# DLRM tower: narrower Gram matmuls, zero fills moved into the selection phase, retuned lookup schedule and extra TensorE activity

A Trainium2 kernel in raw Bass, reviewed for correctness before it was run.

## The reference

~~~python
import numpy as np
import jax
import jax.numpy as jnp
def _softmax(x, axis=-1):
    return jax.nn.softmax(x, axis=axis)
def _gelu(x):
    return jax.nn.gelu(x, approximate=True)
def _silu(x):
    return jax.nn.silu(x)
def _sigmoid(x):
    return jax.nn.sigmoid(x)
def _layernorm(x, axis=-1, eps=1e-05):
    m = jnp.mean(x, axis=axis, keepdims=True)
    v = jnp.var(x, axis=axis, keepdims=True)
    return (x - m) / jnp.sqrt(v + eps)
def _scatter_add(tgt, idx, src, axis=0):
    return tgt.at[idx].add(src)
def _segment_sum(src, seg, n):
    return jax.ops.segment_sum(src, seg, n)
kernel_name = 'mk_dlrm_tower_d1_rec_r8_754774'
def setup_inputs(seed: int=0):
    np.random.seed(seed)
    _w = jnp.asarray
    def _rec_inputs():
        import jax
        import jax.numpy as jnp
        _tk = jax.random.key(seed)
        dense_ctx = jax.random.normal(jax.random.fold_in(_tk, 190), (512, 16), jnp.float32)
        ids = jnp.stack([jax.random.randint(jax.random.fold_in(_tk, 200 + f), (512,), 0, v, jnp.int32) for f, v in enumerate([1250, 1000, 12500, 1250, 125000, 1000, 12500, 1000, 1000, 1250, 1000, 12500, 12500, 12500, 12500, 1250, 1000, 1000, 1250, 12500, 12500, 1250, 1250, 1250, 1250, 1000, 1250])], axis=1)
        tbl_0 = 0.05 * jax.random.normal(jax.random.fold_in(_tk, 500 + 0), (1250, 128), jnp.float32)
        tbl_1 = 0.05 * jax.random.normal(jax.random.fold_in(_tk, 500 + 1), (1000, 128), jnp.float32)
        tbl_2 = 0.05 * jax.random.normal(jax.random.fold_in(_tk, 500 + 2), (12500, 128), jnp.float32)
        tbl_3 = 0.05 * jax.random.normal(jax.random.fold_in(_tk, 500 + 3), (1250, 128), jnp.float32)
        tbl_4 = 0.05 * jax.random.normal(jax.random.fold_in(_tk, 500 + 4), (125000, 128), jnp.float32)
        tbl_5 = 0.05 * jax.random.normal(jax.random.fold_in(_tk, 500 + 5), (1000, 128), jnp.float32)
        tbl_6 = 0.05 * jax.random.normal(jax.random.fold_in(_tk, 500 + 6), (12500, 128), jnp.float32)
        tbl_7 = 0.05 * jax.random.normal(jax.random.fold_in(_tk, 500 + 7), (1000, 128), jnp.float32)
        tbl_8 = 0.05 * jax.random.normal(jax.random.fold_in(_tk, 500 + 8), (1000, 128), jnp.float32)
        tbl_9 = 0.05 * jax.random.normal(jax.random.fold_in(_tk, 500 + 9), (1250, 128), jnp.float32)
        tbl_10 = 0.05 * jax.random.normal(jax.random.fold_in(_tk, 500 + 10), (1000, 128), jnp.float32)
        tbl_11 = 0.05 * jax.random.normal(jax.random.fold_in(_tk, 500 + 11), (12500, 128), jnp.float32)
        tbl_12 = 0.05 * jax.random.normal(jax.random.fold_in(_tk, 500 + 12), (12500, 128), jnp.float32)
        tbl_13 = 0.05 * jax.random.normal(jax.random.fold_in(_tk, 500 + 13), (12500, 128), jnp.float32)
        tbl_14 = 0.05 * jax.random.normal(jax.random.fold_in(_tk, 500 + 14), (12500, 128), jnp.float32)
        tbl_15 = 0.05 * jax.random.normal(jax.random.fold_in(_tk, 500 + 15), (1250, 128), jnp.float32)
        tbl_16 = 0.05 * jax.random.normal(jax.random.fold_in(_tk, 500 + 16), (1000, 128), jnp.float32)
        tbl_17 = 0.05 * jax.random.normal(jax.random.fold_in(_tk, 500 + 17), (1000, 128), jnp.float32)
        tbl_18 = 0.05 * jax.random.normal(jax.random.fold_in(_tk, 500 + 18), (1250, 128), jnp.float32)
        tbl_19 = 0.05 * jax.random.normal(jax.random.fold_in(_tk, 500 + 19), (12500, 128), jnp.float32)
        tbl_20 = 0.05 * jax.random.normal(jax.random.fold_in(_tk, 500 + 20), (12500, 128), jnp.float32)
        tbl_21 = 0.05 * jax.random.normal(jax.random.fold_in(_tk, 500 + 21), (1250, 128), jnp.float32)
        tbl_22 = 0.05 * jax.random.normal(jax.random.fold_in(_tk, 500 + 22), (1250, 128), jnp.float32)
        tbl_23 = 0.05 * jax.random.normal(jax.random.fold_in(_tk, 500 + 23), (1250, 128), jnp.float32)
        tbl_24 = 0.05 * jax.random.normal(jax.random.fold_in(_tk, 500 + 24), (1250, 128), jnp.float32)
        tbl_25 = 0.05 * jax.random.normal(jax.random.fold_in(_tk, 500 + 25), (1000, 128), jnp.float32)
        tbl_26 = 0.05 * jax.random.normal(jax.random.fold_in(_tk, 500 + 26), (1250, 128), jnp.float32)
        _rk = jax.random.fold_in(_tk, 7)
        W_top1 = 0.0521996 * jax.random.normal(jax.random.fold_in(_tk, 801), (367, 512), jnp.float32)
        W_top2 = 0.0441942 * jax.random.normal(jax.random.fold_in(_tk, 802), (512, 256), jnp.float32)
        W_top3 = 0.0625 * jax.random.normal(jax.random.fold_in(_tk, 803), (256, 1), jnp.float32)
        b_top1 = jnp.zeros((512,), jnp.float32)
        b_top2 = jnp.zeros((256,), jnp.float32)
        return (dense_ctx, ids, tbl_0, tbl_1, tbl_2, tbl_3, tbl_4, tbl_5, tbl_6, tbl_7, tbl_8, tbl_9, tbl_10, tbl_11, tbl_12, tbl_13, tbl_14, tbl_15, tbl_16, tbl_17, tbl_18, tbl_19, tbl_20, tbl_21, tbl_22, tbl_23, tbl_24, tbl_25, tbl_26, W_top1, b_top1, W_top2, b_top2, W_top3)
    dense_ctx, ids, tbl_0, tbl_1, tbl_2, tbl_3, tbl_4, tbl_5, tbl_6, tbl_7, tbl_8, tbl_9, tbl_10, tbl_11, tbl_12, tbl_13, tbl_14, tbl_15, tbl_16, tbl_17, tbl_18, tbl_19, tbl_20, tbl_21, tbl_22, tbl_23, tbl_24, tbl_25, tbl_26, W_top1, b_top1, W_top2, b_top2, W_top3 = _rec_inputs()
    def _L0_rec_setup():
        import jax, jax.numpy as jnp
        import numpy as np
        def _tri_indices(num_feas):
            return np.array([i * num_feas + j for j in range(1, num_feas) for i in range(j)], dtype=np.int32)
        key = jax.random.key(seed)
        batch, num_feas, embed_dim = (2048, 27, 128)
        inputs = jax.random.normal(key, (batch, num_feas, embed_dim), dtype=jnp.float32)
        return {'inputs': inputs, 'num_feas': num_feas}
    _L0_rec_all = _L0_rec_setup()
    _L0_rec_in = {k: v for k, v in _L0_rec_all.items() if k in ()}
    del _L0_rec_all
    return {'dense_ctx': dense_ctx, 'ids': ids, 'tbl_0': tbl_0, 'tbl_1': tbl_1, 'tbl_2': tbl_2, 'tbl_3': tbl_3, 'tbl_4': tbl_4, 'tbl_5': tbl_5, 'tbl_6': tbl_6, 'tbl_7': tbl_7, 'tbl_8': tbl_8, 'tbl_9': tbl_9, 'tbl_10': tbl_10, 'tbl_11': tbl_11, 'tbl_12': tbl_12, 'tbl_13': tbl_13, 'tbl_14': tbl_14, 'tbl_15': tbl_15, 'tbl_16': tbl_16, 'tbl_17': tbl_17, 'tbl_18': tbl_18, 'tbl_19': tbl_19, 'tbl_20': tbl_20, 'tbl_21': tbl_21, 'tbl_22': tbl_22, 'tbl_23': tbl_23, 'tbl_24': tbl_24, 'tbl_25': tbl_25, 'tbl_26': tbl_26, 'W_top1': W_top1, 'b_top1': b_top1, 'W_top2': W_top2, 'b_top2': b_top2, 'W_top3': W_top3}
def reference(dense_ctx, ids, tbl_0, tbl_1, tbl_2, tbl_3, tbl_4, tbl_5, tbl_6, tbl_7, tbl_8, tbl_9, tbl_10, tbl_11, tbl_12, tbl_13, tbl_14, tbl_15, tbl_16, tbl_17, tbl_18, tbl_19, tbl_20, tbl_21, tbl_22, tbl_23, tbl_24, tbl_25, tbl_26, W_top1, b_top1, W_top2, b_top2, W_top3):
    import jax
    import jax.numpy as jnp
    def _L0_rec_ref(inputs, num_feas):
        import jax, jax.numpy as jnp
        import numpy as np
        def _tri_indices(num_feas):
            return np.array([i * num_feas + j for j in range(1, num_feas) for i in range(j)], dtype=np.int32)
        dot = jnp.einsum('bnd,bmd->bnm', inputs, inputs)
        idx = jnp.asarray(_tri_indices(num_feas))
        flat = dot.reshape(inputs.shape[0], num_feas * num_feas)
        return flat[:, idx]
    e = jnp.stack([tbl_0[ids[:, 0]], tbl_1[ids[:, 1]], tbl_2[ids[:, 2]], tbl_3[ids[:, 3]], tbl_4[ids[:, 4]], tbl_5[ids[:, 5]], tbl_6[ids[:, 6]], tbl_7[ids[:, 7]], tbl_8[ids[:, 8]], tbl_9[ids[:, 9]], tbl_10[ids[:, 10]], tbl_11[ids[:, 11]], tbl_12[ids[:, 12]], tbl_13[ids[:, 13]], tbl_14[ids[:, 14]], tbl_15[ids[:, 15]], tbl_16[ids[:, 16]], tbl_17[ids[:, 17]], tbl_18[ids[:, 18]], tbl_19[ids[:, 19]], tbl_20[ids[:, 20]], tbl_21[ids[:, 21]], tbl_22[ids[:, 22]], tbl_23[ids[:, 23]], tbl_24[ids[:, 24]], tbl_25[ids[:, 25]], tbl_26[ids[:, 26]]], axis=1)
    z = _L0_rec_ref(e, 27)
    z = z.reshape(z.shape[0], -1)
    h = jnp.concatenate([z, dense_ctx], axis=1)
    h = jnp.maximum(h @ W_top1 + b_top1, 0.0)
    h = jnp.maximum(h @ W_top2 + b_top2, 0.0)
    y = h @ W_top3
    return y
_drawn_inputs = setup_inputs
def setup_inputs(seed=0):
    import zlib
    import numpy as np
    out = dict(_drawn_inputs(seed))
    spreads = {'b_top1': (0.0, 0.1), 'b_top2': (0.0, 0.1)}
    factors = {}
    for name, (base, spread) in spreads.items():
        noise = np.random.default_rng([zlib.crc32(name.encode()), seed]).standard_normal(out[name].shape)
        drawn = base * np.exp(spread * noise) if base else spread * noise
        out[name] = jnp.asarray(drawn.astype(out[name].dtype))
    for name, factor in factors.items():
        out[name] = (out[name] * factor).astype(out[name].dtype)
    return out
~~~

## The kernel before

This version passed the check below.

~~~python
from contextlib import ExitStack
import concourse.bass as bass
import concourse.mybir as mybir
import numpy as np
FP32 = mybir.dt.float32
FP32R = mybir.dt.float32r
INT32 = mybir.dt.int32
ALU = mybir.AluOpType
ACT = mybir.ActivationFunctionType
P = 128
BATCH = 512
DIM = 128
ROWS = [1250, 1000, 12500, 1250, 125000, 1000, 12500, 1000, 1000, 1250, 1000, 12500, 12500, 12500,
        12500, 1250, 1000, 1000, 1250, 12500, 12500, 1250, 1250, 1250, 1250, 1000, 1250]
NF = len(ROWS)
DENSE = 16
H1, H2 = 512, 256
TILES = BATCH // P
CHUNK = 125
SELECTED = sorted(sorted(range(NF), key=lambda f: (ROWS[f], f))[:9], key=lambda f: (ROWS[f], f))
LOOKED_UP = [f for f in range(NF) if f not in SELECTED]
SLOTS = LOOKED_UP + SELECTED
NS, NL = len(SELECTED), len(LOOKED_UP)
CHUNKS = [ROWS[f] // CHUNK for f in SELECTED]
MAX_CHUNKS = max(CHUNKS)
FIRST_CHUNK = [sum(CHUNKS[:k]) for k in range(NS + 1)]
FIRST_ONEHOT = [FIRST_CHUNK[k] - k for k in range(NS + 1)]
CHUNK_OF = [FIRST_CHUNK[k] + c for k in range(NS) for c in range(CHUNKS[k] - 1)]
SIZES = sorted(set(CHUNKS))
PER_BANK = 4
LOOKUP_GROUPS = [list(range(g, min(g + PER_BANK, NL))) for g in range(0, NL, PER_BANK)]
NG = len(LOOKUP_GROUPS)
QUAD = 32
SIDE = P // QUAD
GROUPS = P // SIDE
STEP_GROUPS = 8
STEPS = GROUPS // STEP_GROUPS
WIDTH = 4
def pack_plan():
    copies, pairs = [], []
    blocks = range(1, NF, WIDTH)
    for b0 in blocks:
        rows = min(WIDTH, NF - b0)
        copies.append((b0 * QUAD, QUAD, rows, b0))
        pairs += [(a, b) for b in range(b0, b0 + rows) for a in range(b0)]
    for r in range(1, WIDTH):
        inner = [b0 for b0 in blocks if b0 + r < NF]
        copies.append(((1 + r) * QUAD + 1, WIDTH * (QUAD + 1), len(inner), r))
        pairs += [(b0 + x, b0 + r) for b0 in inner for x in range(r)]
    return copies, pairs
COPIES, PAIRS = pack_plan()
NPAIRS = NF * (NF - 1) // 2
FEATURES = NPAIRS + DENSE
K1 = -(-FEATURES // P)
K2, K3 = H1 // P, H2 // P
WRITTEN = [sum(count * width for _, _, count, width in COPIES[:n]) for n in range(len(COPIES) + 1)]
COPIES_OF = [min(n for n, w in enumerate(WRITTEN) if w >= min((k + 1) * P, NPAIRS)) for k in range(K1)]
ROOM = max(first + step * count for first, step, count, _ in COPIES)
WARM_UP = 10
LATE = 0
ONEHOT_RING = 10
TABLE_RING = 2
IDS_RING = 3
def feature_rows():
    at = []
    for a, b in PAIRS:
        i, j = sorted((SLOTS[a], SLOTS[b]))
        at.append(j * (j - 1) // 2 + i)
    return at + list(range(NPAIRS, FEATURES))
def schedule():
    lookups = [("transpose", t, g) for t in range(TILES) for g in range(NG)]
    order = []
    def add(*steps):
        for step in steps:
            if step[0] == "gram" and step[2] == 0:
                while lookups and lookups[0][1] <= step[1]:
                    order.append(lookups.pop(0))
            order.append(step)
    def add_lookups():
        order.append(lookups.pop(0))
    for k in range(NS):
        add(("select", k))
        if k >= LATE:
            add_lookups()
    for t in range(TILES):
        for c in range(STEPS):
            add(("gram", t, c))
            if lookups and lookups[0][1] <= t + 1:
                add_lookups()
            if t == TILES - 1:
                add(*[[("features", t - 1)], [("layer1", t - 1)], [], [("layer2", t - 1), ("layer3", t - 1)]][c])
            elif t:
                add(("features layer1 layer2 layer3".split()[c], t - 1))
    add(*[(stage, TILES - 1) for stage in ("features", "layer1", "layer2", "layer3")])
    return order
SCHEDULE = schedule()
def tower(nc, dense, ids, ids_rows, tables, w1, b1, w2, b2, w3, out):
    with ExitStack() as ctx:
        def sb(name, shape, dt=FP32):
            return ctx.enter_context(nc.sbuf_tensor(name, shape, dt))
        def ps(name, shape):
            return ctx.enter_context(nc.psum_tensor(name, shape, FP32))
        def sem(name):
            return ctx.enter_context(nc.semaphore(name))
        ids_sb = sb("ids_sb", [P, TILES, NF], INT32)
        rows_sb = sb("rows_sb", [P, TILES, NL, DIM])
        ids_all = sb("ids_all", [CHUNK, IDS_RING, BATCH], INT32)
        raw = sb("raw", [CHUNK, TABLE_RING, MAX_CHUNKS * DIM])
        hi = sb("hi", [CHUNK, TABLE_RING, MAX_CHUNKS * DIM], FP32R)
        lo = sb("lo", [CHUNK, TABLE_RING, MAX_CHUNKS * DIM], FP32R)
        onehot = sb("onehot", [CHUNK, ONEHOT_RING, BATCH], FP32R)
        onehot_last = sb("onehot_last", [CHUNK, 2, BATCH], FP32R)
        distance = sb("distance", [CHUNK, BATCH])
        number_i = sb("number_i", [CHUNK, 2, MAX_CHUNKS], INT32)
        number = sb("number", [CHUNK, 2, MAX_CHUNKS])
        minus_last = sb("minus_last", [CHUNK, 2])
        embT = sb("embT", [P, TILES, GROUPS, SIDE, QUAD])
        identity = sb("identity", [P, P])
        blocks = sb("blocks", [P, GROUPS, NF])
        square = sb("square", [P, ROOM])
        feats = sb("feats", [P, 2, K1 * P])
        featsT = sb("featsT", [P, K1 * P])
        h1T = sb("h1T", [P, K2 * P])
        h2T = sb("h2T", [P, K3 * P])
        y_sb = sb("y_sb", [1, BATCH])
        w1_sb = sb("w1_sb", [P, K1, H1])
        w2_sb = sb("w2_sb", [P, K2, H2])
        w3_sb = sb("w3_sb", [P, K3])
        b1_sb = sb("b1_sb", [P, K2])
        b2_sb = sb("b2_sb", [P, K3])
        rowsT = ps("rowsT", [P, 2, BATCH])
        gram = ps("gram", [P, 2, 2, BATCH])
        mlp = ps("mlp", [P, 2, BATCH])
        ids_in = sem("ids_in")
        gathered = [[sem(f"gathered_{t}_{g}") for g in range(NG)] for t in range(TILES)]
        table_in = [sem(f"table_in_{r}") for r in range(TABLE_RING)]
        ids_all_in = [sem(f"ids_all_in_{r}") for r in range(IDS_RING)]
        w_in = sem("w_in")
        dense_in = [sem(f"dense_in_{t}") for t in range(2)]
        out_done = sem("out_done")
        setup = sem("setup")
        number_done = sem("number_done")
        pad_done = sem("pad_done")
        hi_done = sem("hi_done")
        lo_done = sem("lo_done")
        negated = sem("negated")
        onehot_done = sem("onehot_done")
        distance_done = sem("distance_done")
        last_done = sem("last_done")
        chunk_used = sem("chunk_used")
        transposed = sem("transposed")
        lookups_read = sem("lookups_read")
        selected_read = sem("selected_read")
        gram_full = sem("gram_full")
        blocks_act = sem("blocks_act")
        blocks_dve = sem("blocks_dve")
        square_done = sem("square_done")
        packed = sem("packed")
        featsT_full = sem("featsT_full")
        featsT_done = sem("featsT_done")
        l1_full = sem("l1_full")
        h1_done = sem("h1_done")
        l2_full = sem("l2_full")
        h2_done = sem("h2_done")
        l3_full = sem("l3_full")
        y_done = sem("y_done")
        def block_in(n, q):
            rows = gram[q * QUAD:(q + 1) * QUAD, n % 2, :, 0:4 * SIDE * NF]
            return rows.rearrange("p b (g m) -> p b g m", g=4)[:, :, :, q * NF:(q + 1) * NF]
        def block_out(c, q):
            rows = blocks[q * QUAD:(q + 1) * QUAD, c * STEP_GROUPS:(c + 1) * STEP_GROUPS, :]
            return rows.rearrange("p (b g) f -> p b g f", b=2)
        block = ctx.enter_context(nc.Block())
        @block.sync
        def _(sp):
            sp.dma_start(ids_sb[:, :, :], ids.rearrange("(t p) f -> p t f", p=P)).then_inc(ids_in, 16)
            def load_selected(k):
                f, n = SELECTED[k], CHUNKS[k]
                if k >= IDS_RING:
                    sp.wait_ge(onehot_done, FIRST_ONEHOT[k - IDS_RING + 1])
                    sp.wait_ge(distance_done, k - IDS_RING + 1)
                sp.dma_start(ids_all[:, k % IDS_RING, :],
                             ids_rows[f:f + 1, :].broadcast_to([CHUNK, BATCH])).then_inc(ids_all_in[k % IDS_RING], 16)
                if k < TABLE_RING:
                    return
                sp.wait_ge(hi_done, k - TABLE_RING + 1)
                sp.wait_ge(lo_done, k - TABLE_RING + 1)
                sp.dma_start(raw[:, k % TABLE_RING, 0:n * DIM],
                             tables[f].rearrange("(p c) d -> p (c d)", c=n)).then_inc(table_in[k % TABLE_RING], 16)
            load_selected(0)
            load_selected(1)
            sp.dma_start(w1_sb[:, :, :], w1.rearrange("(k p) n -> p k n", p=P)).then_inc(w_in, 16)
            sp.dma_start(w2_sb[:, :, :], w2.rearrange("(k p) n -> p k n", p=P)).then_inc(w_in, 16)
            for dst, src in ((w3_sb, w3), (b1_sb, b1), (b2_sb, b2)):
                sp.dma_start(dst[:, :], src).then_inc(w_in, 16)
            def load_dense(t):
                if t >= 2:
                    sp.wait_ge(featsT_full, t - 1)
                sp.dma_start(feats[:, t % 2, NPAIRS:FEATURES], dense[t * P:(t + 1) * P, :]).then_inc(dense_in[t % 2], 16)
            load_dense(0)
            load_dense(1)
            for k in range(2, NS):
                load_selected(k)
            load_dense(2)
            load_dense(3)
            sp.wait_ge(y_done, TILES)
            sp.dma_start(out.rearrange("n o -> o n"), y_sb[:, :]).then_inc(out_done, 16)
            sp.wait_ge(out_done, 16)
        @block.gpsimd
        def _(pool):
            for n, chunks in enumerate(SIZES):
                pool.iota(number_i[:, n, 0:chunks], pattern=[[1, chunks]], base=0,
                          channel_multiplier=chunks).then_inc(setup, 1)
            pool.memset(identity[:, :], 0.0).then_inc(setup, 1)
            constants = len(SIZES) + 1
            pool.wait_ge(setup, constants)
            pool.affine_select(out=identity[:, :], in_=identity[:, :], compare_op=ALU.not_equal, fill=1.0,
                               base=0, pattern=[[-1, P]], channel_multiplier=1).then_inc(setup, 1)
            pool.wait_ge(ids_in, 16)
            for t in range(TILES):
                for g, group in enumerate(LOOKUP_GROUPS):
                    for n in group:
                        f = LOOKED_UP[n]
                        pool.indirect_dma_start(
                            rows_sb[:, t, n, :], None, tables[f],
                            bass.IndirectOffsetOnAxis(ap=ids_sb[:, t, f:f + 1], axis=0),
                        ).then_inc(gathered[t][g], 16)
        SETUP = len(SIZES) + 2
        @block.scalar
        def _(act):
            def split_hi(k):
                n, r = CHUNKS[k], k % TABLE_RING
                act.wait_ge(table_in[r], 16 * (k // TABLE_RING + 1))
                if k >= TABLE_RING:
                    act.wait_ge(chunk_used, FIRST_CHUNK[k - TABLE_RING + 1])
                    act.wait_ge(lo_done, k - TABLE_RING + 1)
                act.activation(hi[:, r, 0:n * DIM], raw[:, r, 0:n * DIM], ACT.Copy).then_inc(hi_done, 1)
            def read_selected(k):
                act.wait_ge(chunk_used, FIRST_CHUNK[k + 1])
                act.activation(embT[:, :, :, :, NL + k].rearrange("p t g s -> p t s g"),
                               mlp[:, k % 2, :].rearrange("p (t s g) -> p t s g", t=TILES, s=SIDE),
                               ACT.Copy).then_inc(selected_read, 1)
            def read_lookups(t, g):
                group = LOOKUP_GROUPS[g]
                act.wait_ge(transposed, t * NG + g + 1)
                act.activation(embT[:, t, :, :, group[0]:group[-1] + 1].rearrange("p g s f -> p f s g"),
                               rowsT[:, (t * NG + g) % 2, 0:len(group) * P].rearrange(
                                   "p (f s g) -> p f s g", s=SIDE, g=GROUPS),
                               ACT.Copy).then_inc(lookups_read, 1)
            for k in range(TABLE_RING):
                f, n = SELECTED[k], CHUNKS[k]
                act.dma_start(raw[:, k, 0:n * DIM], tables[f].rearrange("(p c) d -> p (c d)", c=n)).then_inc(table_in[k], 16)
            def select_last(k):
                act.wait_ge(ids_all_in[k % IDS_RING], 16 * (k // IDS_RING + 1))
                size = SIZES.index(CHUNKS[k])
                if k:
                    act.wait_ge(last_done, k)
                act.activation(distance[:, :], ids_all[:, k % IDS_RING, :], ACT.Abs,
                               bias=minus_last[:, size:size + 1]).then_inc(distance_done, 1)
                act.wait_ge(distance_done, k + 1)
                if k >= 2:
                    act.wait_ge(chunk_used, FIRST_CHUNK[k - 1])
                act.activation(onehot_last[:, k % 2, :], distance[:, :], ACT.Relu,
                               bias=1.0, scale=-1.0).then_inc(last_done, 1)
            act.wait_ge(number_done, len(SIZES))
            for n, chunks in enumerate(SIZES):
                act.activation(minus_last[:, n:n + 1], number[:, n, chunks - 1:chunks], ACT.Copy,
                               scale=-1.0).then_inc(negated, 1)
            split_hi(0)
            act.wait_ge(negated, len(SIZES))
            select_last(0)
            split_hi(1)
            for step in SCHEDULE:
                if step[0] == "select":
                    if step[1] + 1 < NS:
                        select_last(step[1] + 1)
                    read_selected(step[1])
                    if step[1] + 2 < NS:
                        split_hi(step[1] + 2)
                elif step[0] == "transpose":
                    read_lookups(step[1], step[2])
                elif step[0] == "gram":
                    _, t, c = step
                    n = t * STEPS + c
                    act.wait_ge(gram_full, n + 1)
                    if t and c == 0:
                        act.wait_ge(square_done, t)
                    for q in range(SIDE // 2):
                        act.activation(block_out(c, q), block_in(n, q), ACT.Copy).then_inc(blocks_act, 1)
                elif step[0] == "layer1":
                    t = step[1]
                    act.wait_ge(w_in, 16 * 5)
                    if t:
                        act.wait_ge(l2_full, K3 * t)
                    for m in range(K2):
                        if m % 2 == 0:
                            act.wait_ge(l1_full, 2 * t + m // 2 + 1)
                        act.activation(h1T[:, m * P:(m + 1) * P], mlp[:, m // 2, (m % 2) * P:(m % 2 + 1) * P],
                                       ACT.Relu, bias=b1_sb[:, m:m + 1]).then_inc(h1_done, 1)
                elif step[0] == "layer2":
                    t = step[1]
                    if t:
                        act.wait_ge(l3_full, t)
                    for m in range(K3):
                        act.wait_ge(l2_full, K3 * t + m + 1)
                        act.activation(h2T[:, m * P:(m + 1) * P], mlp[:, m, 0:P], ACT.Relu,
                                       bias=b2_sb[:, m:m + 1]).then_inc(h2_done, 1)
        @block.vector
        def _(dve):
            dve.memset(embT[:, :, :, :, NF:QUAD].rearrange("p t g s f -> p (t g s) f"), 0.0).then_inc(pad_done, 1)
            dve.memset(feats[:, :, FEATURES:K1 * P], 0.0).then_inc(pad_done, 1)
            dve.wait_ge(setup, SETUP)
            for n, chunks in enumerate(SIZES):
                dve.tensor_copy(number[:, n, 0:chunks], number_i[:, n, 0:chunks]).then_inc(number_done, 1)
            def split_lo(k):
                n, r = CHUNKS[k], k % TABLE_RING
                dve.wait_ge(hi_done, k + 1)
                dve.tensor_tensor(lo[:, r, 0:n * DIM], raw[:, r, 0:n * DIM],
                                  hi[:, r, 0:n * DIM], ALU.subtract).then_inc(lo_done, 1)
            def select(k):
                size = SIZES.index(CHUNKS[k])
                dve.wait_ge(ids_all_in[k % IDS_RING], 16 * (k // IDS_RING + 1))
                for c in range(CHUNKS[k] - 1):
                    n = FIRST_ONEHOT[k] + c
                    if n >= ONEHOT_RING:
                        dve.wait_ge(chunk_used, CHUNK_OF[n - ONEHOT_RING] + 1)
                    dve.tensor_scalar(onehot[:, n % ONEHOT_RING, :], ids_all[:, k % IDS_RING, :],
                                      number[:, size, c:c + 1], None, ALU.is_equal).then_inc(onehot_done, 1)
            dve.wait_ge(number_done, len(SIZES))
            for step in SCHEDULE:
                if step[0] == "select":
                    select(step[1])
                    if step[1] == 0:
                        split_lo(0)
                    if step[1] + 1 < NS:
                        split_lo(step[1] + 1)
                elif step[0] == "gram":
                    _, t, c = step
                    n = t * STEPS + c
                    dve.wait_ge(gram_full, n + 1)
                    if t and c == 0:
                        dve.wait_ge(square_done, t)
                    for q in range(SIDE // 2, SIDE):
                        dve.tensor_copy(block_out(c, q), block_in(n, q)).then_inc(blocks_dve, 1)
                    if c < STEPS - 1:
                        continue
                    dve.wait_ge(blocks_act, 2 * STEPS * (t + 1))
                    dve.wait_ge(blocks_dve, 2 * STEPS * (t + 1))
                    if t:
                        dve.wait_ge(packed, len(COPIES) * t)
                    dve.transpose(square[:, 0:NF * QUAD].rearrange("p (j i) -> p j i", i=QUAD),
                                  blocks[:, :, :].rearrange("p g j -> p j g")).then_inc(square_done, 1)
                    dve.wait_ge(square_done, t + 1)
                    if t >= 2:
                        dve.wait_ge(featsT_full, t - 1)
                    at = 0
                    for first, pitch, count, width in COPIES:
                        src = square[:, first:first + pitch * count].rearrange("p (r x) -> p r x", x=pitch)
                        dst = feats[:, t % 2, at:at + count * width].rearrange("p (r x) -> p r x", x=width)
                        dve.tensor_copy(dst, src[:, :, 0:width]).then_inc(packed, 1)
                        at += count * width
                elif step[0] == "features":
                    t = step[1]
                    dve.wait_ge(featsT_full, t + 1)
                    if t:
                        dve.wait_ge(l1_full, 2 * t)
                    dve.tensor_copy(featsT[:, :], mlp[:, 0, 0:K1 * P]).then_inc(featsT_done, 1)
                elif step[0] == "layer3":
                    t = step[1]
                    dve.wait_ge(l3_full, t + 1)
                    dve.tensor_copy(y_sb[:, t * P:(t + 1) * P], mlp[0:1, 0, 0:P]).then_inc(y_done, 1)
        @block.tensor
        def _(pe):
            pe.wait_ge(setup, SETUP)
            for _ in range(WARM_UP):
                pe.matmul(mlp[:, 1, 0:P], identity[:, :], identity[:, :], start=True, stop=True)
            for step in SCHEDULE:
                kind, t = step[0], step[1]
                if kind == "select":
                    k = t
                    r = k % TABLE_RING
                    n = CHUNKS[k]
                    bank = mlp[:, k % 2, :]
                    if k >= 2:
                        pe.wait_ge(selected_read, k - 1)
                    pe.wait_ge(hi_done, k + 1)
                    def moving(c):
                        if c == n - 1:
                            pe.wait_ge(last_done, k + 1)
                            return onehot_last[:, k % 2, :]
                        q = FIRST_ONEHOT[k] + c
                        pe.wait_ge(onehot_done, q + 1)
                        return onehot[:, q % ONEHOT_RING, :]
                    if k == 0:
                        for c in range(n):
                            pe.matmul(bank, hi[:, r, c * DIM:(c + 1) * DIM], moving(c), start=(c == 0), stop=False)
                        pe.wait_ge(lo_done, 1)
                        for c in range(n):
                            pe.matmul(bank, lo[:, r, c * DIM:(c + 1) * DIM], moving(c), start=False,
                                      stop=(c == n - 1)).then_inc(chunk_used, 1)
                        continue
                    pe.wait_ge(lo_done, k + 1)
                    for c in range(n):
                        ones = moving(c)
                        pe.matmul(bank, hi[:, r, c * DIM:(c + 1) * DIM], ones, start=(c == 0), stop=False)
                        pe.matmul(bank, lo[:, r, c * DIM:(c + 1) * DIM], ones, start=False,
                                  stop=(c == n - 1)).then_inc(chunk_used, 1)
                elif kind == "transpose":
                    g = step[2]
                    pe.wait_ge(gathered[t][g], 16 * len(LOOKUP_GROUPS[g]))
                    n = t * NG + g
                    if n >= 2:
                        pe.wait_ge(lookups_read, n - 1)
                    for x, m in enumerate(LOOKUP_GROUPS[g]):
                        last = pe.transpose(rowsT[:, n % 2, x * P:(x + 1) * P], rows_sb[:, t, m, :], identity[:, :])
                    last.then_inc(transposed, 1)
                elif kind == "gram":
                    c = step[2]
                    n = t * STEPS + c
                    if c == 0:
                        pe.wait_ge(pad_done, 2)
                        pe.wait_ge(selected_read, NS)
                        pe.wait_ge(lookups_read, NG * (t + 1))
                    if n >= 2:
                        pe.wait_ge(blocks_act, 2 * (n - 1))
                        pe.wait_ge(blocks_dve, 2 * (n - 1))
                    for g in range(STEP_GROUPS):
                        first = c * STEP_GROUPS + g
                        padded = embT[:, t, first, :, :].rearrange("p s f -> p (s f)")
                        four = embT[:, t, first, :, 0:NF]
                        last = pe.matmul(gram[:, n % 2, g // 4, (g % 4) * SIDE * NF:(g % 4 + 1) * SIDE * NF],
                                         padded, four, start=True, stop=True)
                    last.then_inc(gram_full, 1)
                elif kind == "features":
                    if t:
                        pe.wait_ge(y_done, t)
                    for k in range(K1):
                        if k == K1 - 1:
                            pe.wait_ge(dense_in[t % 2], 16 * (t // 2 + 1))
                        pe.wait_ge(packed, len(COPIES) * t + COPIES_OF[k])
                        last = pe.transpose(mlp[:, 0, k * P:(k + 1) * P], feats[:, t % 2, k * P:(k + 1) * P], identity[:, :])
                    last.then_inc(featsT_full, 1)
                elif kind == "layer1":
                    pe.wait_ge(w_in, 16 * 5)
                    pe.wait_ge(featsT_done, t + 1)
                    for m in range(K2):
                        for k in range(K1):
                            last = pe.matmul(mlp[:, m // 2, (m % 2) * P:(m % 2 + 1) * P], w1_sb[:, k, m * P:(m + 1) * P],
                                             featsT[:, k * P:(k + 1) * P], start=(k == 0), stop=(k == K1 - 1))
                        if m % 2:
                            last.then_inc(l1_full, 1)
                elif kind == "layer2":
                    for m in range(K3):
                        for k in range(K2):
                            pe.wait_ge(h1_done, K2 * t + max(k + 1, 2))
                            last = pe.matmul(mlp[:, m, 0:P], w2_sb[:, k, m * P:(m + 1) * P],
                                             h1T[:, k * P:(k + 1) * P], start=(k == 0), stop=(k == K2 - 1))
                        last.then_inc(l2_full, 1)
                elif kind == "layer3":
                    for k in range(K3):
                        pe.wait_ge(h2_done, K3 * t + k + 1)
                        last = pe.matmul(mlp[0:1, 0, 0:P], w3_sb[:, k:k + 1], h2T[:, k * P:(k + 1) * P],
                                         start=(k == 0), stop=(k == K3 - 1))
                    last.then_inc(l3_full, 1)
def kernel(**inputs):
    import concourse.bacc as bacc
    from concourse.bass_utils import run_bass_kernel_spmd
    def columns(v):
        return np.ascontiguousarray(np.asarray(v).reshape(-1, P).T)
    w1 = np.asarray(inputs["W_top1"])
    w1_rows = np.zeros((K1 * P, H1), w1.dtype)
    w1_rows[:FEATURES] = w1[feature_rows()]
    ids = np.ascontiguousarray(inputs["ids"])
    arrays = {
        "in_dense": np.ascontiguousarray(inputs["dense_ctx"]),
        "in_ids": ids,
        "in_ids_rows": np.ascontiguousarray(ids.T),
        **{f"in_tbl_{f}": np.ascontiguousarray(inputs[f"tbl_{f}"]) for f in range(NF)},
        "in_w1": w1_rows,
        "in_b1": columns(inputs["b_top1"]),
        "in_w2": np.ascontiguousarray(inputs["W_top2"]),
        "in_b2": columns(inputs["b_top2"]),
        "in_w3": columns(inputs["W_top3"]),
    }
    nc = bacc.Bacc("TRN2", target_bir_lowering=False, num_devices=1)
    dram = {name: nc.dram_tensor(name, a.shape, mybir.dt.from_np(a.dtype), kind="ExternalInput").ap()
            for name, a in arrays.items()}
    y = nc.dram_tensor("out_y", (BATCH, 1), FP32, kind="ExternalOutput").ap()
    tower(nc, dram["in_dense"], dram["in_ids"], dram["in_ids_rows"], [dram[f"in_tbl_{f}"] for f in range(NF)],
          dram["in_w1"], dram["in_b1"], dram["in_w2"], dram["in_b2"], dram["in_w3"], y)
    return run_bass_kernel_spmd(nc, [arrays], core_ids=[0]).results[0]["out_y"]
~~~

## The change

The change shortens the start-up and tail of the tower kernel. Each Gram matmul now computes only the first 123 output rows, and the rows it leaves out of `blocks` are zeroed once. The zero fills move from the front of the Vector queue into the one-hot selection phase, the id load moves to the GpSimd queue, and the first hi/lo split no longer waits for the chunk numbers. Lookup transposes are spread differently over the Gram steps, and a few dummy matmuls keep TensorE warm before the last MLP.

~~~diff
--- before.py
+++ after.py
@@ -31,8 +31,9 @@
 LOOKUP_GROUPS = [list(range(g, min(g + PER_BANK, NL))) for g in range(0, NL, PER_BANK)]
 NG = len(LOOKUP_GROUPS)
 QUAD = 32
 SIDE = P // QUAD
+USED = (SIDE - 1) * QUAD + NF
 GROUPS = P // SIDE
 STEP_GROUPS = 8
 STEPS = GROUPS // STEP_GROUPS
 WIDTH = 4
@@ -55,10 +56,12 @@
 K2, K3 = H1 // P, H2 // P
 WRITTEN = [sum(count * width for _, _, count, width in COPIES[:n]) for n in range(len(COPIES) + 1)]
 COPIES_OF = [min(n for n, w in enumerate(WRITTEN) if w >= min((k + 1) * P, NPAIRS)) for k in range(K1)]
 ROOM = max(first + step * count for first, step, count, _ in COPIES)
-WARM_UP = 10
-LATE = 0
+WARM_UP = 8
+KEEP_BUSY = 4
+LATE = 1
+SPREAD = [1, 1, 1, 2]
 ONEHOT_RING = 10
 TABLE_RING = 2
 IDS_RING = 3
 def feature_rows():
@@ -84,10 +87,11 @@
             add_lookups()
     for t in range(TILES):
         for c in range(STEPS):
             add(("gram", t, c))
-            if lookups and lookups[0][1] <= t + 1:
-                add_lookups()
+            for _ in range(SPREAD[c]):
+                if lookups and lookups[0][1] <= t + 1:
+                    add_lookups()
             if t == TILES - 1:
                 add(*[[("features", t - 1)], [("layer1", t - 1)], [], [("layer2", t - 1), ("layer3", t - 1)]][c])
             elif t:
                 add(("features layer1 layer2 layer3".split()[c], t - 1))
@@ -164,17 +168,16 @@
         h2_done = sem("h2_done")
         l3_full = sem("l3_full")
         y_done = sem("y_done")
         def block_in(n, q):
-            rows = gram[q * QUAD:(q + 1) * QUAD, n % 2, :, 0:4 * SIDE * NF]
+            rows = gram[q * QUAD:min((q + 1) * QUAD, USED), n % 2, :, 0:4 * SIDE * NF]
             return rows.rearrange("p b (g m) -> p b g m", g=4)[:, :, :, q * NF:(q + 1) * NF]
         def block_out(c, q):
-            rows = blocks[q * QUAD:(q + 1) * QUAD, c * STEP_GROUPS:(c + 1) * STEP_GROUPS, :]
+            rows = blocks[q * QUAD:min((q + 1) * QUAD, USED), c * STEP_GROUPS:(c + 1) * STEP_GROUPS, :]
             return rows.rearrange("p (b g) f -> p b g f", b=2)
         block = ctx.enter_context(nc.Block())
         @block.sync
         def _(sp):
-            sp.dma_start(ids_sb[:, :, :], ids.rearrange("(t p) f -> p t f", p=P)).then_inc(ids_in, 16)
             def load_selected(k):
                 f, n = SELECTED[k], CHUNKS[k]
                 if k >= IDS_RING:
                     sp.wait_ge(onehot_done, FIRST_ONEHOT[k - IDS_RING + 1])
@@ -207,8 +210,9 @@
             sp.dma_start(out.rearrange("n o -> o n"), y_sb[:, :]).then_inc(out_done, 16)
             sp.wait_ge(out_done, 16)
         @block.gpsimd
         def _(pool):
+            pool.dma_start(ids_sb[:, :, :], ids.rearrange("(t p) f -> p t f", p=P)).then_inc(ids_in, 16)
             for n, chunks in enumerate(SIZES):
                 pool.iota(number_i[:, n, 0:chunks], pattern=[[1, chunks]], base=0,
                           channel_multiplier=chunks).then_inc(setup, 1)
             pool.memset(identity[:, :], 0.0).then_inc(setup, 1)
@@ -261,13 +265,13 @@
                 if k >= 2:
                     act.wait_ge(chunk_used, FIRST_CHUNK[k - 1])
                 act.activation(onehot_last[:, k % 2, :], distance[:, :], ACT.Relu,
                                bias=1.0, scale=-1.0).then_inc(last_done, 1)
+            split_hi(0)
             act.wait_ge(number_done, len(SIZES))
             for n, chunks in enumerate(SIZES):
                 act.activation(minus_last[:, n:n + 1], number[:, n, chunks - 1:chunks], ACT.Copy,
                                scale=-1.0).then_inc(negated, 1)
-            split_hi(0)
             act.wait_ge(negated, len(SIZES))
             select_last(0)
             split_hi(1)
             for step in SCHEDULE:
@@ -306,10 +310,8 @@
                         act.activation(h2T[:, m * P:(m + 1) * P], mlp[:, m, 0:P], ACT.Relu,
                                        bias=b2_sb[:, m:m + 1]).then_inc(h2_done, 1)
         @block.vector
         def _(dve):
-            dve.memset(embT[:, :, :, :, NF:QUAD].rearrange("p t g s f -> p (t g s) f"), 0.0).then_inc(pad_done, 1)
-            dve.memset(feats[:, :, FEATURES:K1 * P], 0.0).then_inc(pad_done, 1)
             dve.wait_ge(setup, SETUP)
             for n, chunks in enumerate(SIZES):
                 dve.tensor_copy(number[:, n, 0:chunks], number_i[:, n, 0:chunks]).then_inc(number_done, 1)
             def split_lo(k):
@@ -326,18 +328,24 @@
                         dve.wait_ge(chunk_used, CHUNK_OF[n - ONEHOT_RING] + 1)
                     dve.tensor_scalar(onehot[:, n % ONEHOT_RING, :], ids_all[:, k % IDS_RING, :],
                                       number[:, size, c:c + 1], None, ALU.is_equal).then_inc(onehot_done, 1)
             dve.wait_ge(number_done, len(SIZES))
+            zeros = {2: embT[:, :, :, :, NF:QUAD].rearrange("p t g s f -> p (t g s) f"),
+                     4: blocks[P - QUAD:P, :, :], 5: feats[:, :, FEATURES:K1 * P]}
             for step in SCHEDULE:
                 if step[0] == "select":
                     select(step[1])
+                    if step[1] in zeros:
+                        dve.memset(zeros[step[1]], 0.0).then_inc(pad_done, 1)
                     if step[1] == 0:
                         split_lo(0)
                     if step[1] + 1 < NS:
                         split_lo(step[1] + 1)
                 elif step[0] == "gram":
                     _, t, c = step
                     n = t * STEPS + c
+                    if n == 0:
+                        dve.wait_ge(pad_done, 3)
                     dve.wait_ge(gram_full, n + 1)
                     if t and c == 0:
                         dve.wait_ge(square_done, t)
                     for q in range(SIDE // 2, SIDE):
@@ -371,10 +379,12 @@
                     dve.tensor_copy(y_sb[:, t * P:(t + 1) * P], mlp[0:1, 0, 0:P]).then_inc(y_done, 1)
         @block.tensor
         def _(pe):
             pe.wait_ge(setup, SETUP)
-            for _ in range(WARM_UP):
-                pe.matmul(mlp[:, 1, 0:P], identity[:, :], identity[:, :], start=True, stop=True)
+            def keep_busy(times):
+                for _ in range(times):
+                    pe.matmul(mlp[:, 1, 0:P], identity[:, :], identity[:, :], start=True, stop=True)
+            keep_busy(WARM_UP)
             for step in SCHEDULE:
                 kind, t = step[0], step[1]
                 if kind == "select":
                     k = t
@@ -417,19 +427,19 @@
                 elif kind == "gram":
                     c = step[2]
                     n = t * STEPS + c
                     if c == 0:
-                        pe.wait_ge(pad_done, 2)
+                        pe.wait_ge(pad_done, 3)
                         pe.wait_ge(selected_read, NS)
                         pe.wait_ge(lookups_read, NG * (t + 1))
                     if n >= 2:
                         pe.wait_ge(blocks_act, 2 * (n - 1))
                         pe.wait_ge(blocks_dve, 2 * (n - 1))
                     for g in range(STEP_GROUPS):
                         first = c * STEP_GROUPS + g
-                        padded = embT[:, t, first, :, :].rearrange("p s f -> p (s f)")
+                        padded = embT[:, t, first, :, :].rearrange("p s f -> p (s f)")[:, 0:USED]
                         four = embT[:, t, first, :, 0:NF]
-                        last = pe.matmul(gram[:, n % 2, g // 4, (g % 4) * SIDE * NF:(g % 4 + 1) * SIDE * NF],
+                        last = pe.matmul(gram[0:USED, n % 2, g // 4, (g % 4) * SIDE * NF:(g % 4 + 1) * SIDE * NF],
                                          padded, four, start=True, stop=True)
                     last.then_inc(gram_full, 1)
                 elif kind == "features":
                     if t:
@@ -439,8 +449,10 @@
                             pe.wait_ge(dense_in[t % 2], 16 * (t // 2 + 1))
                         pe.wait_ge(packed, len(COPIES) * t + COPIES_OF[k])
                         last = pe.transpose(mlp[:, 0, k * P:(k + 1) * P], feats[:, t % 2, k * P:(k + 1) * P], identity[:, :])
                     last.then_inc(featsT_full, 1)
+                    if t == TILES - 1:
+                        keep_busy(KEEP_BUSY)
                 elif kind == "layer1":
                     pe.wait_ge(w_in, 16 * 5)
                     pe.wait_ge(featsT_done, t + 1)
                     for m in range(K2):
~~~

## The check

The check is the build for the chip, then a run in the instruction-level simulator with its race detector on. The run must end, and the outputs must be finite and agree with the reference within bounds. The ways it can end:

A. it passes
B. a data race: two accesses to the same memory (SBUF, PSUM or DRAM) that nothing orders, a PSUM bank conflict among them
C. a semaphore race: a wait that different increments can meet, or an increment or clear that is not ordered with a wait and can change what the wait sees
D. deadlock or hang: instructions wait on each other for ever, whether the build finds the cycle, the simulator stops, or the run times out
E. NaN or inf turns up in an output or on the way
F. wrong values: finite, but they differ from the reference by more than the check allows
G. a read of memory that was never written or still holds another tile's data, or an access out of bounds
H. the build refuses the kernel: no space, an operand or instruction that the hardware rules do not allow, or a check of the builder such as low-precision accumulation
I. the chip stops the program with an error

## The review, before the run

**Constants.** `USED` = 3·32+27 = 123. Eight selected tables have 8 chunks and one has 10. `NS`=9, `NL`=18, `NG`=5, `K1`=3 and `FEATURES`=367.

**Narrow Gram: rows left out.**
- The matmul writes `gram[0:USED, ...]` with 123 stationary columns and 108 moving columns. Four groups take 432 of a bank's 512 floats. The operands are plain FP32, and an odd M already occurs in layer 3 (M=1).
- PSUM partitions 123–127 are now never written. `block_in` for q=3 stops at `min((q + 1) * QUAD, USED)`, so they are never read. `block_out` has the same 27 partitions from start 96, so the shapes match.
- The 32×32 `dve.transpose` still reads all of `blocks`. Rows 123–127 come from the memset of `blocks[P - QUAD:P, :, :]`, and no later tile overwrites them.
- That memset overlaps the q=3 copies on partitions 96–122. `if n == 0: dve.wait_ge(pad_done, 3)` orders it before the first copy.
- ACT writes partitions 0–63 only.

**Zero fills moved.**
- There are three memsets, at selects 2, 4 and 5, each incrementing `pad_done`. Both waits ask for the full 3, so no partial count can satisfy them.
- PE waits before the first Gram, which also precedes every `features` transpose that reads the `feats` padding.
- The `embT` fill can now run beside ACT's `read_selected` and `read_lookups`. It writes columns 27–31 of each 32, while ACT writes 0–17 and 18–26, so no bytes are shared.
- Interleaved disjoint writes of this kind were already accepted. The earlier `feats` memset was unordered with the dense DMAs, and its span enclosed the second one. This place deserves the least trust, because it depends on the detector judging exact elements.

**`keep_busy(KEEP_BUSY)` into `mlp[:, 1, 0:P]`.**
- It runs after the transposes of `features` for t=3. The last reader of bank 1 is ACT's second layer-2 activation for t=2.
- PE has already passed `pe.wait_ge(h2_done, K3 * t + k + 1)` = 6 in layer 3 of t=2, so that read is finished.
- DVE reads `featsT` from bank 0 meanwhile, so there is no bank collision.
- Layer 1 of t=3 then restarts bank 1 with `start=True` on the same engine, and ACT reads it only after `l1_full`.

**Schedule.**
- With `LATE`=1, eight lookups go into the selection phase: tile 0's five and three of tile 1. (1,3) and (1,4) follow Gram steps (0,0) and (0,1).
- Tiles 2 and 3 are spread 1, 1, 1, 2 over the preceding tile. All twenty are issued, in order, before their tile's Gram.
- PE and ACT walk the same `SCHEDULE`. Back-to-back transposes 13 and 14 need `lookups_read` 12 and 13. ACT provides them in order, after the copies of Gram steps (1,1) and (1,2), with no cycle.
- PE's Gram at t=3 needs 20 reads, and ACT has no earlier wait on that Gram.

**Start-up order.**
- `split_hi(0)` now precedes the `number_done` wait. It needs only `table_in[0]`, whose DMA ACT issued itself, so nothing circular appears.
- `minus_last` still follows `number_done`, and `select_last(0)` still follows `negated`.
- The id load on the Pool queue has the same dtype and layout. `pool.wait_ge(ids_in, 16)` still precedes the gathers, and `setup` still totals 4.

**One-hot, hi/lo and ids rings.** Their waits are unchanged. With no transpose after select 0, PE's select 1 needs hi 2, lo 2 and its one-hots. None of these depends on a later PE step.

**Numerics.** The sums for the used rows are the same. The discarded rows were zero before and are zero now.

**Access patterns.** Slicing after `rearrange` is already done in `block_in`. A start at partition 96 with 27 or 32 partitions stays inside the last quadrant.

Chances: A 90%, B 4%, C 1%, D 1%, E 0.5%, F 1%, G 1%, H 1%, I 0.5%.

Forecast: A

## The result

The version passed the check.

## An earlier try

An earlier version of this change failed with a data race:

~~~text
RaceCondition: Serialization hazard (Pool instruction with Q7 core 6 writing SBUF partitions 96-111 then Pool instruction with Q7 core 0 writing SBUF partitions 96-111): the earlier instruction is Pool instruction #9 and engine Pool is only synchronized with Pool instructions through #4 when the current instruction issues; two Q7 cores both reading, or both writing, the same 16 SBUF partitions at the same time can corrupt data and hang the Pool engine (seen on trn2 hardware). Make the Pool engine wait for the earlier instruction's completion before it issues the current one.
Earlier instruction:
I-113 :  PL Memset out=[dt.float32@identity_set:[[128, 128], [1, 128]]] mode=Const constant=0  update:S[setup]++1
Current instruction:
I-114 :  PL Memset out=[dt.float32@blocks_set+82944:[[864, 32], [1, 864]]] mode=Const constant=0  update:S[blocks_zeroed]++1
~~~

From that version to this one:

~~~diff
--- before.py
+++ after.py
@@ -156,7 +156,6 @@
         lookups_read = sem("lookups_read")
         selected_read = sem("selected_read")
         gram_full = sem("gram_full")
-        blocks_zeroed = sem("blocks_zeroed")
         blocks_act = sem("blocks_act")
         blocks_dve = sem("blocks_dve")
         square_done = sem("square_done")
@@ -217,7 +216,6 @@
                 pool.iota(number_i[:, n, 0:chunks], pattern=[[1, chunks]], base=0,
                           channel_multiplier=chunks).then_inc(setup, 1)
             pool.memset(identity[:, :], 0.0).then_inc(setup, 1)
-            pool.memset(blocks[P - QUAD:P, :, :], 0.0).then_inc(blocks_zeroed, 1)
             constants = len(SIZES) + 1
             pool.wait_ge(setup, constants)
             pool.affine_select(out=identity[:, :], in_=identity[:, :], compare_op=ALU.not_equal, fill=1.0,
@@ -313,8 +311,6 @@
                                        bias=b2_sb[:, m:m + 1]).then_inc(h2_done, 1)
         @block.vector
         def _(dve):
-            dve.memset(embT[:, :, :, :, NF:QUAD].rearrange("p t g s f -> p (t g s) f"), 0.0).then_inc(pad_done, 1)
-            dve.memset(feats[:, :, FEATURES:K1 * P], 0.0).then_inc(pad_done, 1)
             dve.wait_ge(setup, SETUP)
             for n, chunks in enumerate(SIZES):
                 dve.tensor_copy(number[:, n, 0:chunks], number_i[:, n, 0:chunks]).then_inc(number_done, 1)
@@ -333,10 +329,13 @@
                     dve.tensor_scalar(onehot[:, n % ONEHOT_RING, :], ids_all[:, k % IDS_RING, :],
                                       number[:, size, c:c + 1], None, ALU.is_equal).then_inc(onehot_done, 1)
             dve.wait_ge(number_done, len(SIZES))
-            dve.wait_ge(blocks_zeroed, 1)
+            zeros = {2: embT[:, :, :, :, NF:QUAD].rearrange("p t g s f -> p (t g s) f"),
+                     4: blocks[P - QUAD:P, :, :], 5: feats[:, :, FEATURES:K1 * P]}
             for step in SCHEDULE:
                 if step[0] == "select":
                     select(step[1])
+                    if step[1] in zeros:
+                        dve.memset(zeros[step[1]], 0.0).then_inc(pad_done, 1)
                     if step[1] == 0:
                         split_lo(0)
                     if step[1] + 1 < NS:
@@ -344,6 +343,8 @@
                 elif step[0] == "gram":
                     _, t, c = step
                     n = t * STEPS + c
+                    if n == 0:
+                        dve.wait_ge(pad_done, 3)
                     dve.wait_ge(gram_full, n + 1)
                     if t and c == 0:
                         dve.wait_ge(square_done, t)
@@ -427,7 +428,7 @@
                     c = step[2]
                     n = t * STEPS + c
                     if c == 0:
-                        pe.wait_ge(pad_done, 2)
+                        pe.wait_ge(pad_done, 3)
                         pe.wait_ge(selected_read, NS)
                         pe.wait_ge(lookups_read, NG * (t + 1))
                     if n >= 2:
~~~

## Which parts matter

Each of these was run through the same check:

- the change without its part at lines 88 to 176 (from `if lookups and lookups[0][1] <= t + 1:`) of the kernel before: failed with a data race ("RaceCondition: Single-core race (core 0) / WRITE(ids_sb) without proper synchronization with prior op WRITE(ids_sb) that updates ids_in to 16, but this WRITE only waited on ids_in >= 0. Both are SDMA packets (numbered per (queue, engine) ring, over the whole run, in the order their producers registered them): prior is packets on HWDGE queue of SP (qSPDynamicHW) engines 0,1,2,3,4,5,6,7,8,9,10,11,12,13,14,15 (#0 on engine 0); current is packets on SWDGE queue 0 (qPoolDynamic) engines 0,1,2,3,4,5,6,7,8,9,10,11,12,13,14,15 (#0 on engine 0): different DMA que")

## Why

The riskiest place is the zero fill of the last quadrant of `blocks`. `block_out` now stops at `min((q + 1) * QUAD, USED)`, so the q=3 copies write partitions 96–122 and no longer reach 123–127. `dve.transpose` still reads all 128 partitions of `blocks`. Rows 123–127 therefore depend on the memset of `blocks[P - QUAD:P, :, :]` at select 4. It covers 96–127, and `if n == 0: dve.wait_ge(pad_done, 3)` completes it before the first copy into 96–122. Without the memset the transpose would read never-written SBUF. The VectorE wait is not the sole guard: `pe.wait_ge(pad_done, 3)` before the first Gram also orders the fill before the copies, through `gram_full`. The omission of the memset was not run.

The earlier try shows what this fill met on GpSimd. There the memset stood on GpSimd, straight after the identity memset, with no wait between. The tool reported Q7 core 6 and then Q7 core 0 both writing partitions 96–111. The message shows core 0 serving the first 16 partitions of an instruction that starts at 96. The remaining unwaited Pool compute instructions, the two iotas and the identity memset, all start at partition 0 and pass. That a common start keeps the same core on the same partitions is inferred from this. A wait before the Pool memset, as the message asks, was not run; this version moved the fill to VectorE.

`pad_done` has exactly three increments, at selects 2, 4 and 5, and VectorE and TensorE both wait for 3. All nine selects precede the first Gram, so the wait can be met. The `embT` fill is still needed: `[:, 0:USED]` drops only the last block's five pad columns and keeps the other three blocks' pads. A leftover `pe.wait_ge(pad_done, 2)` would no longer have covered the third fill by itself, though `selected_read` at `NS` still depends on one-hots that VectorE issues after that fill (not run).

The id load moved queues. With the part at lines 88 to 176 left out, the SP load stays beside the new Pool load. The run then failed with a race between two writes of `ids_sb`, both counted on `ids_in`. In the final version only Pool loads `ids_sb`, and `pool.wait_ge(ids_in, 16)` stands before the gathers. That part also holds the use of `SPREAD` and the `block_in` and `block_out` limits, so the run tells nothing about those; the id race came first.

The extra matmuls write `mlp[:, 1, 0:P]` after the last `features` transposes. TensorE has by then passed `pe.wait_ge(h2_done, K3 * t + k + 1)` for t=2, k=1, which is 6, so ScalarE's last read of bank 1 for t=2 is over. VectorE copies `featsT` from bank 0 at that time. Aiming the extra matmuls at bank 0 would have overwritten the transposes and met that read (not run).

The schedule stays consistent because TensorE and ScalarE walk the same `SCHEDULE`. Eight lookups fall in the selects and two after Gram steps (0,0) and (0,1). Tiles 2 and 3 use 1+1+1+2 = 5 each. All twenty are issued before their tile's Gram.

The early `split_hi(0)` waits only on `table_in[0]`, whose DMA ScalarE issued itself.

No run shows whether the change is faster, or isolates `LATE`, `SPREAD` or `KEEP_BUSY`.

## On a chip

The pass does not show that the four extra matmuls keep TensorE at its warm clock: the Trainium skill's page "TensorE: Matmul & The Clock Gate" describes a free-running activity window of about 3.4 µs, so the effect can vary between runs. Nothing shown measures this kernel on a chip.

## The review in hindsight

The forecast was right. The deciding step was following the five dropped rows to their one remaining reader: "Rows 123–127 come from the memset of `blocks[P - QUAD:P, :, :]`", together with the `pad_done` wait of 3 that orders that fill before the first copy. The bank 1 argument, with `h2_done` = 6, closed the other new writer with a number.

One real gap lies in the id load. The review says it "has the same dtype and layout" and that the wait still precedes the gathers, but never says that the SP load of `ids_sb` was deleted. The left-out run shows that this deletion is what the move rests on, since two loads of `ids_sb` race. The removed line stands in the diff.

The place given the least trust, disjoint interleaved writes into `embT`, drew no report from the check.

## What to carry to other kernels

When a kernel computes fewer rows, find every later reader that still takes the full tile, and check that the rows left over are written before that reader runs, and that a fill which overlaps the neighbouring writes is ordered before them. Putting a small fill on GpSimd needs a completion wait or an explicit drain if an earlier Pool instruction wrote the same partitions from a different start partition, because different Q7 cores may serve them. When a load moves to another queue, confirm that the old load is gone, since two unordered loads of one buffer race even though both bring the same data.
